# Prologue rework: one merged layer norm for the query tokens, first-context statistics and half of its fp16 split moved to VectorE, fp16 halves of the tokens moved to GpSimd

A Trainium2 kernel in raw Bass, reviewed for correctness before it was run.

## The reference

~~~python
import numpy as np
import jax
import jax.numpy as jnp
def _softmax(x, axis=-1):
    return jax.nn.softmax(x, axis=axis)
def _gelu(x):
    return jax.nn.gelu(x, approximate=True)
def _silu(x):
    return jax.nn.silu(x)
def _sigmoid(x):
    return jax.nn.sigmoid(x)
def _layernorm(x, axis=-1, eps=1e-05):
    m = jnp.mean(x, axis=axis, keepdims=True)
    v = jnp.var(x, axis=axis, keepdims=True)
    return (x - m) / jnp.sqrt(v + eps)
def _scatter_add(tgt, idx, src, axis=0):
    return tgt.at[idx].add(src)
def _segment_sum(src, seg, n):
    return jax.ops.segment_sum(src, seg, n)
kernel_name = 'mk_flamingo_gated_d1_seqx_r8_e6acc1'
def setup_inputs(seed: int=0):
    np.random.seed(seed)
    _w = jnp.asarray
    def _rec_inputs():
        import jax
        import jax.numpy as jnp
        _rk = jax.random.key(seed)
        x = -0.000125 + 0.9999 * jax.random.normal(jax.random.fold_in(_rk, 1), (16, 56, 128), jnp.float32)
        _lenS = 56 - jax.random.randint(jax.random.fold_in(_rk, 7), (16,), 0, max(1, 56 // 4) + 1, jnp.int32)
        _lenS2 = 1500 - jax.random.randint(jax.random.fold_in(_rk, 8), (16,), 0, max(1, 1500 // 4) + 1, jnp.int32)
        _ctx_1024P = jax.random.normal(jax.random.fold_in(_rk, 11), (16, 16, 128), jnp.float32)
        _ctx_1024c = jax.random.dirichlet(jax.random.fold_in(_rk, 511), 0.3 * jnp.ones((16,), jnp.float32), (16, 1500))
        _ctx_1024t = jnp.einsum('bsk,bkd->bsd', _ctx_1024c, _ctx_1024P)
        _ctx_1024t = _ctx_1024t * jax.lax.rsqrt(jnp.mean(jnp.square(_ctx_1024t)) + 1e-12) * 0.953939
        ctx_1024 = -0.000514642 + 1.00011 * (_ctx_1024t + 0.3 * jax.random.normal(jax.random.fold_in(_rk, 611), (16, 1500, 128), jnp.float32))
        _validS = jnp.arange(56)[None, :] < _lenS[:, None]
        _validS2 = jnp.arange(1500)[None, :] < _lenS2[:, None]
        _causal = jnp.tril(jnp.ones((56, 56), dtype=bool))
        mask_BxS2_bf1 = jnp.ones((16, 1500), dtype=bool)
        _g = jax.random.normal(jax.random.fold_in(_rk, 9001), (2, 1), jnp.float32)
        _g = jnp.sign(_g) * jnp.maximum(jnp.abs(_g), 1.0) + (_g == 0) * 1.0
        g_xattn = _g[0]
        g_ffn = _g[1]
        return (x, ctx_1024, mask_BxS2_bf1, g_xattn, g_ffn)
    x, ctx_1024, mask_BxS2_bf1, g_xattn, g_ffn = _rec_inputs()
    def _L0_xattn_setup():
        import jax, jax.numpy as jnp
        import numpy as np
        EPS = 1e-06
        NUM_HEADS = 16
        DIM_HEADS = 64
        def _ln(x, scale, bias):
            mu = jnp.mean(x, axis=-1, keepdims=True)
            var = jnp.mean(jnp.square(x - mu), axis=-1, keepdims=True)
            return (x - mu) * jax.lax.rsqrt(var + EPS) * scale + bias
        key = jax.random.key(seed)
        ks = jax.random.split(key, 8)
        b, n, m, dim, ctx_dim = (8, 512, 32, 128, 128)
        inner = NUM_HEADS * DIM_HEADS
        x = jax.random.normal(ks[0], (b, n, dim), dtype=jnp.float32)
        context = jax.random.normal(ks[1], (b, m, ctx_dim), dtype=jnp.float32)
        mask = jnp.ones((b, m), dtype=bool)
        Wq = jax.random.normal(ks[2], (dim, inner), dtype=jnp.float32) / np.sqrt(dim)
        Wkv = jax.random.normal(ks[3], (ctx_dim, 2 * inner), dtype=jnp.float32) / np.sqrt(ctx_dim)
        null_kv = jax.random.normal(ks[4], (2, DIM_HEADS), dtype=jnp.float32)
        Wo = jax.random.normal(ks[5], (inner, dim), dtype=jnp.float32) / np.sqrt(inner)
        return {'x': x, 'context': context, 'mask': mask, 'ln1_s': jnp.ones((dim,), jnp.float32), 'ln1_b': jnp.zeros((dim,), jnp.float32), 'lnc_s': jnp.ones((ctx_dim,), jnp.float32), 'lnc_b': jnp.zeros((ctx_dim,), jnp.float32), 'Wq': Wq, 'Wkv': Wkv, 'null_kv': null_kv, 'Wo': Wo, 'lno_s': jnp.ones((dim,), jnp.float32), 'lno_b': jnp.zeros((dim,), jnp.float32)}
    _L0_xattn_all = _L0_xattn_setup()
    _L0_xattn_in = {k: v for k, v in _L0_xattn_all.items() if k in ('ln1_s', 'ln1_b', 'lnc_s', 'lnc_b', 'Wq', 'Wkv', 'null_kv', 'Wo', 'lno_s', 'lno_b')}
    del _L0_xattn_all
    def _L0_ffn_setup():
        import jax, jax.numpy as jnp
        import numpy as np
        B, S, H, F, E = (4, 256, 128, 512, 8)
        key = jax.random.key(seed)
        ks = jax.random.split(key, 8)
        s = 1.0 / np.sqrt(H)
        sf = 1.0 / np.sqrt(F)
        return {'x': jax.random.normal(ks[0], (B, S, H), jnp.float32), 'wr': jax.random.uniform(ks[1], (H, E), jnp.float32, -s, s), 'br': jax.random.uniform(ks[2], (E,), jnp.float32, -s, s), 'w1': jax.random.uniform(ks[3], (E, H, F), jnp.float32, -s, s), 'b1': jax.random.uniform(ks[4], (E, F), jnp.float32, -s, s), 'w2': jax.random.uniform(ks[5], (E, F, H), jnp.float32, -sf, sf), 'b2': jax.random.uniform(ks[6], (E, H), jnp.float32, -sf, sf)}
    _L0_ffn_all = _L0_ffn_setup()
    _L0_ffn_in = {k: v for k, v in _L0_ffn_all.items() if k in ('wr', 'br', 'w1', 'b1', 'w2', 'b2')}
    del _L0_ffn_all
    return {'x': x, 'ctx_1024': ctx_1024, 'mask_BxS2_bf1': mask_BxS2_bf1, 'g_xattn': g_xattn, 'g_ffn': g_ffn, 'L0_xattn_ln1_s': _L0_xattn_in['ln1_s'], 'L0_xattn_ln1_b': _L0_xattn_in['ln1_b'], 'L0_xattn_lnc_s': _L0_xattn_in['lnc_s'], 'L0_xattn_lnc_b': _L0_xattn_in['lnc_b'], 'L0_xattn_Wq': _L0_xattn_in['Wq'], 'L0_xattn_Wkv': _L0_xattn_in['Wkv'], 'L0_xattn_null_kv': _L0_xattn_in['null_kv'], 'L0_xattn_Wo': _L0_xattn_in['Wo'], 'L0_xattn_lno_s': _L0_xattn_in['lno_s'], 'L0_xattn_lno_b': _L0_xattn_in['lno_b'], 'L0_ffn_wr': _L0_ffn_in['wr'], 'L0_ffn_br': _L0_ffn_in['br'], 'L0_ffn_w1': _L0_ffn_in['w1'], 'L0_ffn_b1': _L0_ffn_in['b1'], 'L0_ffn_w2': _L0_ffn_in['w2'], 'L0_ffn_b2': _L0_ffn_in['b2']}
def reference(x, ctx_1024, mask_BxS2_bf1, g_xattn, g_ffn, L0_xattn_ln1_s, L0_xattn_ln1_b, L0_xattn_lnc_s, L0_xattn_lnc_b, L0_xattn_Wq, L0_xattn_Wkv, L0_xattn_null_kv, L0_xattn_Wo, L0_xattn_lno_s, L0_xattn_lno_b, L0_ffn_wr, L0_ffn_br, L0_ffn_w1, L0_ffn_b1, L0_ffn_w2, L0_ffn_b2):
    import jax
    import jax.numpy as jnp
    def _L0_xattn_ref(x, context, mask, ln1_s, ln1_b, lnc_s, lnc_b, Wq, Wkv, null_kv, Wo, lno_s, lno_b):
        import jax, jax.numpy as jnp
        import numpy as np
        EPS = 1e-06
        NUM_HEADS = 16
        DIM_HEADS = 64
        def _ln(x, scale, bias):
            mu = jnp.mean(x, axis=-1, keepdims=True)
            var = jnp.mean(jnp.square(x - mu), axis=-1, keepdims=True)
            return (x - mu) * jax.lax.rsqrt(var + EPS) * scale + bias
        b, n, _ = x.shape
        h, d = (NUM_HEADS, DIM_HEADS)
        scale = h ** (-0.5)
        xn = _ln(x, ln1_s, ln1_b)
        cn = _ln(context, lnc_s, lnc_b)
        q = xn @ Wq
        kv = cn @ Wkv
        k, v = jnp.split(kv, 2, axis=-1)
        def to_heads(t):
            return t.reshape(t.shape[0], t.shape[1], h, d).transpose(0, 2, 1, 3)
        q, k, v = (to_heads(q), to_heads(k), to_heads(v))
        nk = jnp.broadcast_to(null_kv[0], (b, h, 1, d))
        nv = jnp.broadcast_to(null_kv[1], (b, h, 1, d))
        k = jnp.concatenate((nk, k), axis=2)
        v = jnp.concatenate((nv, v), axis=2)
        sim = jnp.einsum('bhid,bhjd->bhij', q * scale, k)
        mfull = jnp.pad(mask, ((0, 0), (1, 0)), constant_values=True)[:, None, None, :]
        max_neg = -jnp.finfo(sim.dtype).max
        sim = jnp.where(mfull, sim, max_neg)
        attn = jax.nn.softmax(sim, axis=-1)
        out = jnp.einsum('bhij,bhjd->bhid', attn, v)
        out = out.transpose(0, 2, 1, 3).reshape(b, n, h * d)
        out = out @ Wo
        return _ln(out, lno_s, lno_b)
    def _L0_ffn_ref(x, wr, br, w1, b1, w2, b2):
        import jax, jax.numpy as jnp
        import numpy as np
        B, S, H, F, E = (4, 256, 128, 512, 8)
        scores = jnp.einsum('bsh,he->bse', x, wr) + br
        expert_id = jnp.argmax(scores, axis=-1)
        h = jnp.einsum('bsh,ehf->ebsf', x, w1) + b1[:, None, None, :]
        h = jax.nn.gelu(h, approximate=False)
        y = jnp.einsum('ebsf,efh->ebsh', h, w2) + b2[:, None, None, :]
        one_hot = jax.nn.one_hot(expert_id, E, dtype=x.dtype)
        out = jnp.einsum('ebsh,bse->bsh', y, one_hot)
        return out
    x = x + jnp.tanh(g_xattn[0]) * _L0_xattn_ref(_layernorm(x, axis=-1), ctx_1024, mask_BxS2_bf1, L0_xattn_ln1_s, L0_xattn_ln1_b, L0_xattn_lnc_s, L0_xattn_lnc_b, L0_xattn_Wq, L0_xattn_Wkv, L0_xattn_null_kv, L0_xattn_Wo, L0_xattn_lno_s, L0_xattn_lno_b)
    x = x + jnp.tanh(g_ffn[0]) * _L0_ffn_ref(_layernorm(x, axis=-1), L0_ffn_wr, L0_ffn_br, L0_ffn_w1, L0_ffn_b1, L0_ffn_w2, L0_ffn_b2)
    return x
_drawn_inputs = setup_inputs
def setup_inputs(seed=0):
    import zlib
    import numpy as np
    out = dict(_drawn_inputs(seed))
    spreads = {'L0_xattn_ln1_s': (1.0, 0.2),
     'L0_xattn_ln1_b': (0.0, 0.1),
     'L0_xattn_lnc_s': (1.0, 0.2),
     'L0_xattn_lnc_b': (0.0, 0.1),
     'L0_xattn_lno_s': (1.0, 0.2),
     'L0_xattn_lno_b': (0.0, 0.1)}
    factors = {'L0_xattn_null_kv': 3.369, 'L0_ffn_b1': 4.16, 'L0_ffn_b2': 2.95}
    for name, (base, spread) in spreads.items():
        noise = np.random.default_rng([zlib.crc32(name.encode()), seed]).standard_normal(out[name].shape)
        drawn = base * np.exp(spread * noise) if base else spread * noise
        out[name] = jnp.asarray(drawn.astype(out[name].dtype))
    for name, factor in factors.items():
        out[name] = (out[name] * factor).astype(out[name].dtype)
    return out
~~~

## The kernel before

This version passed the check below.

Parts that the change does not touch are left out, as marked.

~~~python
import concourse.bass as bass
from concourse import mybir
from contextlib import ExitStack
def gated_cross_attention_moe_kernel(nc, x, ctx, mask, cols, rows, Wq, Wkv, Wo, wr, w1, b1, w2, b2,
                                     ident_f32, ident_f16, out):
    fp32, fp16 = mybir.dt.float32, mybir.dt.float16
    ALU = mybir.AluOpType
    ACT = mybir.ActivationFunctionType
    AX = mybir.AxisListType.X
    B, NQ, D = x.shape
    NKEY = ctx.shape[1]
    INNER = Wq.shape[1]
    H = 16
    DH = INNER // H
    NP = H // 2
    E, _, F = w1.shape
    FC = F // 128
    NC = 12
    CK = NKEY // NC
    R = H * NQ
    HR = R // 2
    RT = R // 128
    KB = NKEY // 3
    NMX = 3 * RT
    TT = 2 * NQ
    NT = B // 2
    NTOK = B * NQ
    GT = NT // 2
    NG = 2
    GTOK = GT * TT
    HC = NC // 2
    PB = 4
    ATT_SCALE = float(H) ** -0.5
    W_SCALE = 64.0
    SHIFT = 10 * 0.6931471805599453
    MASKED = 60000.0
    MASK_BIAS = 1.0e37
    TP = CK + 1
# ... lines 39 to 41 left out
    r_dram = nc.dram_tensor("r_scratch", (2, R), fp32, kind="Internal").ap()
    es = ExitStack()
    with es:
        def sb(name, shape, dt=fp32):
            return es.enter_context(nc.sbuf_tensor(name, shape, dt))
        def sem(name):
            return es.enter_context(nc.semaphore(name))
# ... lines 49 to 56 left out
        PP = sb("PP", [128, 2, PB, R], fp16)
# ... lines 58 to 68 left out
        M = sb("M", [D, H, D])
# ... lines 70 to 88 left out
        T = sb("T", [D, D])
# ... lines 90 to 101 left out
        NH = 2 * FC * GTOK
# ... lines 103 to 108 left out
        WvT = sb("WvT", [128, NP, D])
        x_s = sb("x_s", [TT, NT, D])
        y_s = sb("y_s", [TT, NT, D])
        xn = sb("xn", [TT, NT, D])
        st8 = sb("st8", [TT, NT, 6])
        mu8 = sb("mu8", [TT, NT])
        rs8 = sb("rs8", [TT, NT])
        t81 = sb("t81", [TT, NT])
        t82 = sb("t82", [TT, NT])
        xT = sb("xT", [D, NTOK])
        xTh = sb("xTh", [D, NTOK], fp16)
        xTl = sb("xTl", [D, NTOK], fp16)
        wr_s = sb("wr_s", [D, E])
        b1_s = sb("b1_s", [E * FC, 128])
        b1T = sb("b1T", [128, E * FC])
        b2_s = sb("b2_s", [E, D])
        sc = sb("sc", [TT, NT, E])
        scm = sb("scm", [TT, NT])
        eqm = sb("eqm", [TT, NT, E])
        erow = sb("erow", [TT, E])
        esel = sb("esel", [TT, NT])
        oneh = sb("oneh", [TT, NT, E])
        onehs = sb("onehs", [TT, NT, E])
        onehT = sb("onehT", [E, NT, TT])
        wst = sb("wst", [D, 2, 2, F])
        wh = sb("wh", [128, E, 2, F], fp16)
        wl = sb("wl", [128, E, 2, F], fp16)
        moe = sb("moe", [TT, NT, D])
        b2s = sb("b2s", [TT, GT, D])
        S = es.enter_context(nc.psum_tensor("S", [128, 4, 512], fp32))
        A = es.enter_context(nc.psum_tensor("A", [128, 2, 512], fp32))
        X = es.enter_context(nc.psum_tensor("X", [128, 2, 512], fp32))
        Xh = X[:, :, :].bitcast(fp16)
        XT = [Xh[:, i, 0:HC * TP].rearrange("p (c k) -> p c k", k=TP) for i in range(2)]
# ... lines 143 to 150 left out
        ld_m = sem("ld_m")
        mask_ready = sem("mask_ready")
        ld_ctx = [sem("ld_ctx_even"), sem("ld_ctx_odd")]
        ld_f = sem("ld_f")
# ... lines 155 to 160 left out
        dve_step = sem("dve_step")
        pool_step = sem("pool_step")
        pool_gate = sem("pool_gate")
        sp_gate = sem("sp_gate")
        const_ready = sem("const_ready")
        t_ready = sem("t_ready")
        wt_ready = sem("wt_ready")
        wt_copied = sem("wt_copied")
        fold_k = sem("fold_k")
        fold_v = sem("fold_v")
        g_ready = sem("g_ready")
        ghi_done = sem("ghi_done")
        glo_done = sem("glo_done")
        m_ready = sem("m_ready")
        m_copied = sem("m_copied")
        c0_small = sem("c0_small")
        z0_done = sem("z0_done")
        nv_ready = sem("nv_ready")
        x1_done = sem("x1_done")
        x8_stats = sem("x8_stats")
        x8_small = sem("x8_small")
        xt_in = sem("xt_in")
        xt_ready = sem("xt_ready")
        xt_copied = sem("xt_copied")
        sim_done = sem("sim_done")
        hi_done = sem("hi_done")
        e_done = sem("e_done")
        lo_done = sem("lo_done")
        pv_done = sem("pv_done")
        a_copied = sem("a_copied")
        zt_ready = sem("zt_ready")
# ... lines 192 to 204 left out
        slot_done = sem("slot_done")
        stats_done = sem("stats_done")
        zc_done = sem("zc_done")
        mb_done = sem("mb_done")
        split1_done = sem("split1_done")
        split2h_done = sem("split2h_done")
        split2_done = sem("split2_done")
        r_done = sem("r_done")
        an_done = sem("an_done")
# ... lines 214 to 220 left out
        sc_copied = sem("sc_copied")
        xhl_done = sem("xhl_done")
        oneh_done = sem("oneh_done")
        ohT_ready = sem("ohT_ready")
# ... lines 225 to 253 left out
        EXPERTS_SPLIT = {0: (0, 1), 1: (2, 3), B - 2: (4, 5), B - 1: (6, 7)}
        EXPERTS_LOADED = {0: (2, 3), 1: (4, 5), B - 2: (6, 7)}
# ... lines 256 to 260 left out
        STEADY = [flags(4), flags(5)]
# ... lines 262 to 273 left out
        def _(sp):
            sp.dma_start(x_s[:, :, :], x_v).then_inc(ld_x, 16)
            sp.dma_start(Wq_s, Wq).then_inc(ld_wq, 16)
            sp.dma_start(raw[:, 0], ctx_v[0]).then_inc(ld_ctx[0], 16)
# ... lines 278 to 298 left out
            def body(b, p, f):
                if f["load"]:
                    wait_ge(zc_done, b + 2)
                    wait_ge(stats_done, b + 2)
                    sp.dma_start(raw[:, 1 - p], ctx_v[b + 3]).then_inc(ld_ctx[1 - p], 16)
                if f["tail"]:
# ... lines 305 to 324 left out
            sp.wait_ge(r_done, b - 1)
            sp.dma_start(S7[:, :], Af[0:1, :].rearrange("o (r t) -> o r t", t=RT)).then_inc(s7_in, 16)
            sp.wait_ge(r_done, b)
            sp.dma_start(r_dram[0, :].rearrange("(r t) -> r t", t=RT), R7[:, :]).then_inc(r_out, 16)
            sp.wait_ge(r_out, 16 * b)
            sp.wait_ge(an_done, b - 1)
            sp.dma_start(Rb[:, :], r_dram[0:1, :].partition_broadcast(128)).then_inc(rb_in, 16)
            for g in range(NG):
                sp.wait_ge(fin_done, g + 1)
                sp.dma_start(out_v[:, g * GT:(g + 1) * GT, :], xn[:, g * GT:(g + 1) * GT, :]).then_inc(out_done, 16)
            sp.wait_ge(out_done, 16 * NG)
        @block.gpsimd
        def _(pool):
            wait_ge = waiter(pool, pool_gate)
            ch = Chain(pool_step, wait_ge)
            def ln_small(s, m, r, t1, t2, eps, done=None):
                n = m.shape[1]
                ch.link(pool.tensor_tensor(t1, s[:, :, 1], s[:, :, 4], ALU.add))
                ch.link(pool.tensor_scalar(m, t1, 0.5, 0.0, ALU.mult, ALU.add))
                ch.link(pool.tensor_tensor(t1, s[:, :, 1], s[:, :, 4], ALU.subtract))
                ch.link(pool.tensor_tensor(t2, t1, t1, ALU.mult))
                ch.link(pool.tensor_scalar(t1, t2, D / 4.0, float(D) * eps, ALU.mult, ALU.add))
                ch.link(pool.tensor_tensor(t2, s[:, :, 2], s[:, :, 5], ALU.add))
                ch.link(pool.tensor_tensor(t2, t1, t2, ALU.add))
                ch.link(pool.tensor_scalar(t1, t2, 1.0 / D, 0.0, ALU.mult, ALU.add))
                ins = pool.tensor_tensor(r, t1, mhalf[0:m.shape[0], 0:n], ALU.pow)
                ins.then_inc(done, 1) if done else ch.link(ins)
            def wide(v):
                return v.unsqueeze(2).broadcast_to([CK, NC, D])
            def znorm():
                ln_small(st[:, :, :], mu[:, :], rs[:, :], tmp1[:, :], tmp2[:, :], 1e-6)
            def centre(p):
                ins = pool.tensor_tensor(zf[:, :, :], raw[:, p], wide(mu[:, :]), ALU.subtract)
                ins.then_inc(zc_done, 1)
                return ins
            def scale():
                ch.link(pool.tensor_tensor(zf[:, :, :], zf[:, :, :], wide(rs[:, :]), ALU.mult))
            def split(n, p, c0, done, hi_done=None):
                cols = mcol[:, n, c0:c0 + HC] if isinstance(n, int) else \
                    mcol[:, :, :].rearrange("p b c -> p (b c)")[:, bass.ds(n * NC + c0, HC)]
                ch.link(pool.tensor_copy(zh[:, p, c0:c0 + HC, 0], cols))
                hi, lo, z = zh[:, p, c0:c0 + HC, 1:D], zl[:, p, c0:c0 + HC, 1:D], zf[:, c0:c0 + HC, 1:D]
                ins = pool.tensor_scalar(hi, z, 1.0, 0.0, ALU.mult, ALU.add)
                if hi_done:
                    ins.then_inc(hi_done, 1)
                    wait_ge(hi_done, n + 1)
                else:
                    ch.link(ins)
                pool.tensor_tensor(lo, z, hi, ALU.subtract).then_inc(done, 1)
            def split_expert(e):
                w = wst[:, e % 2]
                pool.wait_ge(ld_we[e % 2], 32 * (e // 2 + 1))
                ch.link(pool.tensor_scalar(w, w, W_SCALE, 0.0, ALU.mult, ALU.add))
                ch.link(pool.tensor_scalar(wh[:, e], w, 1.0, 0.0, ALU.mult, ALU.add))
                pool.tensor_tensor(wl[:, e], w, wh[:, e], ALU.subtract).then_inc(wsplit, 1)
            pool.memset(mhalf[:, :], -0.5)
            pool.memset(zl[:, :, :, 0:1], 0.0)
            for e in range(E):
                pool.memset(erow[:, e:e + 1], float(e - E))
            ch.link(pool.memset(rowmask[:, :], 1.0 / W_SCALE))
            ch.link(pool.memset(rowmask[0:1, :], 0.0))
            ch.link(pool.memset(rowbias[:, :], 0.0))
            ch.link(pool.memset(rowbias[0:1, :], -1.0))
            pool.memset(T[0:1, :], 0.0).then_inc(const_ready, 1)
            def ln_tiles(i, eps, n):
                pool.wait_ge(x8_stats, i + 1)
                ln_small(st8[:, 0:n, :], mu8[:, 0:n], rs8[:, 0:n], t81[:, 0:n], t82[:, 0:n], eps, x8_small)
            ln_tiles(0, 1e-5, NT)
            pool.wait_ge(stats_done, 1)
            ln_small(st[:, :, :], mu[:, :], rs[:, :], tmp1[:, :], tmp2[:, :], 1e-6, c0_small)
            ln_tiles(1, 1e-6, NT)
            pool.wait_ge(mask_ready, 1)
            pool.wait_ge(z0_done, 1)
            split(0, 0, 0, split1_done)
            split(0, 0, HC, split2_done, split2h_done)
            pool.tensor_copy(mb[:, 0, :], mbias[:, 0, :]).then_inc(mb_done, 1)
            def body(b, p, f):
                if f["prep"] and f["main"]:
                    if f["tail"]:
                        wait_ge(pv_done, NC * b)
                        wait_ge(e_done, NC * b)
                    split(b + 1, 1 - p, HC, split2_done, split2h_done)
                    rows = mbias[:, b + 1, :] if isinstance(b, int) else \
                        mbias[:, :, :].rearrange("p b c -> p (b c)")[:, bass.ds((b + 1) * NC, NC)]
                    pool.tensor_copy(mb[:, 1 - p, :], rows).then_inc(mb_done, 1)
                if f["znext"]:
                    wait_ge(stats_done, b + 3)
                    znorm()
                    wait_ge(split2_done, b + 2)
                    centre(p)
                    wait_ge(zc_done, b + 3)
                    scale()
                    if f["main"]:
                        wait_ge(pv_done, NC * b + HC)
                    split(b + 2, p, 0, split1_done)
                if f["group"]:
                    ln_tiles(2, 1e-6, GT)
                    ln_tiles(3, 1e-5, GT)
                if f["tail"]:
                    wait_ge(rb_in, 16 * b)
                    if f["b_ge2"] and p == 1:
                        wait_ge(y_ready, b - 1)
                    pool.tensor_tensor(An[:, :, 1 - p, :], Af[:, :].rearrange("d (h n) -> d h n", n=NQ),
                                       Rb[:, :].rearrange("d (h n) -> d h n", n=NQ), ALU.mult).then_inc(an_done, 1)
                for e in f["wexp"]:
                    split_expert(e)
            LN_STEPS = 9
            PER = 1 + LN_STEPS + 1 + 2
            for b in (-1, 0, 1):
                body(b, b % 2, flags(b))
            n0 = ch.n
            with pool.Fori(2, B - 3, 2) as i:
                ch.base, ch.n = PER * i - 2 * PER + n0, 0
                body(i, 0, STEADY[0])
                assert ch.n == PER
                body(i + 1, 1, STEADY[1])
                assert ch.n == 2 * PER
            ch.base, ch.n = 0, n0 + (B - 4) * PER
            for b in (B - 2, B - 1):
                body(b, b % 2, flags(b))
            b = B
            wait_ge(rb_in, 16 * b)
            pool.tensor_tensor(An[:, :, 1, :], Af[:, :].rearrange("d (h n) -> d h n", n=NQ),
                               Rb[:, :].rearrange("d (h n) -> d h n", n=NQ), ALU.mult).then_inc(an_done, 1)
            ln_tiles(4, 1e-6, GT)
            pool.wait_ge(x8_small, 5)
            ts = slice(GT, NT)
            y, x1, xn1 = y_s[:, ts, :], x_s[:, ts, :], xn[:, ts, :]
            def tiles(v):
                return v.unsqueeze(2).broadcast_to([TT, GT, D])
            def features(v):
                return v.unsqueeze(1).broadcast_to([TT, GT, D])
            pool.wait_ge(tanh_done, 1)
            ch.link(pool.tensor_tensor(y, y, tiles(mu8[:, 0:GT]), ALU.subtract))
            ch.link(pool.tensor_tensor(y, y, tiles(rs8[:, 0:GT]), ALU.mult))
            ch.link(pool.tensor_tensor(y, y, features(lno_s), ALU.mult))
            ch.link(pool.tensor_tensor(y, y, features(lno_b), ALU.add))
            ch.link(pool.tensor_tensor(y, y, tiles(gates[:, 0:1].broadcast_to([TT, GT])), ALU.mult))
            pool.tensor_tensor(x1, x1, y, ALU.add).then_inc(x1_done, 1)
            ln_tiles(5, 1e-5, GT)
            pool.wait_ge(x8_small, 6)
            ch.link(pool.tensor_tensor(xn1, x1, tiles(mu8[:, 0:GT]), ALU.subtract))
            pool.tensor_tensor(xn1, xn1, tiles(rs8[:, 0:GT]), ALU.mult).then_inc(xt_in, 1)
            pool.wait_ge(xt_copied, 4)
            ch.link(pool.tensor_scalar(xTh[:, GTOK:NTOK], xT[:, GTOK:NTOK], 1.0, 0.0, ALU.mult, ALU.add))
            pool.tensor_tensor(xTl[:, GTOK:NTOK], xT[:, GTOK:NTOK], xTh[:, GTOK:NTOK], ALU.subtract).then_inc(xhl_done, 1)
        @block.scalar
        def _(act):
            act.dma_start(cols_s[:, :], cols).then_inc(ld_cols, 16)
            act.dma_start(idf[:, :], ident_f32).then_inc(ld_idf, 16)
            act.dma_start(idh[:, :], ident_f16).then_inc(ld_idh, 16)
            for s in range(6):
                dst = (WqT, WkT, WvT)[s // 2]
                act.wait_ge(wt_ready, s + 1)
                act.activation(dst[:, 4 * (s % 2):4 * (s % 2) + 4, :].rearrange("p t d -> p (t d)"),
                               X[:, s % 2, :], ACT.Copy, scale=ATT_SCALE * W_SCALE if s < 2 else 1.0).then_inc(wt_copied, 1)
            for s in range(4):
                h0 = 8 * (s // 2) + s % 2
                act.wait_ge(g_ready, s + 1)
                act.activation(Gh[:, h0:h0 + 7:2, :], S[:, s, :].rearrange("p (t d) -> p t d", d=D),
                               ACT.Copy).then_inc(ghi_done, 1)
            def xt_copy(i, scale, bias):
                act.wait_ge(xt_ready, i + 1)
                act.activation(xT[:, (i % 2) * GTOK:(i % 2 + 1) * GTOK], (A[:, i] if i < 2 else X[:, 1])[:, 0:GTOK],
                               ACT.Identity, scale=scale, bias=bias).then_inc(xt_copied, 1)
            act.wait_ge(ld_cols, 16)
            xt_copy(0, ln1_s, ln1_b)
            xt_copy(1, ln1_s, ln1_b)
            def exps(b, c, p, between=None):
                k = c % PB
                s = S[0:CK, 2 * (c % 2):2 * (c % 2) + 2, 0:HR]
                act.wait_ge(sim_done, NC * b + c + 1)
                if not (isinstance(b, int) and NC * b + c < PB):
# ... lines 498 to 510 left out
            def zt_copy(nb, p, j):
                dst, done = ((zTh, zth_copied), (zTl, ztl_copied))[j % 2]
                c0 = HC * CK * (j // 2)
                act.wait_ge(zt_ready, 4 * nb + j + 1)
                act.activation(dst[:, p, c0:c0 + HC * CK].rearrange("p (c k) -> p c k", k=CK),
                               XT[j % 2][:, :, 0:CK], ACT.Copy).then_inc(done, 1)
            def queries(n, p, j):
                query_hi(n, p, j, X[:, j, 0:HR])
# ... lines 519 to 527 left out
            def body(b, p, f):
# ... lines 529 to 531 left out
                for c in range(NC):
                    if (f["main"] and c + 2 < NC) or (f["prep"] and c + 2 >= NC):
                        exps(*ahead(b, c), p if c + 2 < NC else np_,
                             (lambda: shifts(nb, np_)) if c == 9 and f["main"] and f["prep"] else
                             (lambda j=c - 10: queries(b + 2, p, j)) if between(c) else None)
                    if c >= 10 and f["znext"] and not between(c):
                        queries(b + 2, p, c - 10)
# ... lines 539 to 572 left out
            def hidden(g):
                n, f = divmod(g, FC)
                s = S[:, g % 4, 0:GTOK]
                act.wait_ge(h_ready, g + 1)
                act.activation(s, s, ACT.Gelu, scale=1.0 / W_SCALE,
# ... lines 578 to 582 left out
            def one_hot_copy(g):
                act.wait_ge(ohT_ready, g + 1)
                act.activation(onehT[:, g * GT:(g + 1) * GT, :].rearrange("e t n -> e (t n)"), X[0:E, 1, 0:GTOK],
                               ACT.Copy).then_inc(ohT_copied, 1)
            def bias2_copy(g):
# ... lines 588 to 604 left out
        def _(dve):
            ch = Chain(dve_step, dve.wait_ge)
            def stats(dst, src, n, done):
                for c in range(n):
                    ins = dve.bn_stats(dst[:, c, :], src[:, c, :])
                ins.then_inc(done, 1)
            def wide8(v, n=NT):
                return v.unsqueeze(2).broadcast_to([TT, n, D])
            def wide12(v):
                return v.unsqueeze(2).broadcast_to([CK, NC, D])
            def apply_norm(i, dst, src, n, done):
                dve.wait_ge(x8_small, i + 1)
                ch.link(dve.tensor_tensor(dst, src, wide8(mu8[:, 0:n], n), ALU.subtract))
                ins = dve.tensor_tensor(dst, dst, wide8(rs8[:, 0:n], n), ALU.mult)
                ch.link(ins) if done is None else ins.then_inc(done, 1)
            def build_t():
                dve.wait_ge(const_ready, 1)
                dve.wait_ge(ld_cols, 16)
                dve.wait_ge(ld_idf, 16)
                ch.link(dve.tensor_scalar(T[:, :], idf[:, :], lnc_s, None, ALU.mult))
                ch.link(dve.tensor_scalar(T[0:1, :], T[0:1, :], 0.0, lnc_s[0:1, :], ALU.mult, ALU.subtract))
                ch.link(dve.tensor_copy(T[:, 0:1], lnc_b))
                dve.tensor_copy(nvrep[:, :], nv_c.broadcast_to([128, TT])).then_inc(t_ready, 1)
            def mask_columns():
                dve.wait_ge(ld_m, 16)
                ch.link(dve.tensor_copy(maskf[:, :, :], mask_s[:, :, :]))
                ch.link(dve.tensor_scalar(mbias[:, :, :], maskf[:, :, :], 1.0, MASK_BIAS, ALU.subtract, ALU.mult))
                dve.tensor_scalar(mcol[:, :, :], maskf[:, :, :], 1.0 - MASKED, MASKED, ALU.mult,
                                  ALU.add).then_inc(mask_ready, 1)
            def g_low(s):
                h0 = 8 * (s // 2) + s % 2
                dve.wait_ge(ghi_done, s + 1)
                dve.tensor_tensor(Gl[:, h0:h0 + 7:2, :], S[:, s, :].rearrange("p (t d) -> p t d", d=D),
                                  Gh[:, h0:h0 + 7:2, :], ALU.subtract).then_inc(glo_done, 1)
            def halves_hi(i):
                cs = slice((i % 2) * GTOK, (i % 2 + 1) * GTOK)
                dve.wait_ge(xt_copied, i + 1)
                ch.link(dve.tensor_copy(xTh[:, cs], xT[:, cs]))
            def halves_lo(i):
                cs = slice((i % 2) * GTOK, (i % 2 + 1) * GTOK)
                dve.tensor_tensor(xTl[:, cs], xT[:, cs], xTh[:, cs], ALU.subtract).then_inc(xhl_done, 1)
            dve.wait_ge(ld_x, 16)
            stats(st8, x_s, NT, x8_stats)
            build_t()
            dve.wait_ge(ld_ctx[0], 16)
            stats(st, raw[:, 0], NC, stats_done)
            apply_norm(0, xn[:, :, :], x_s[:, :, :], NT, None)
            stats(st8, xn, NT, x8_stats)
            mask_columns()
            dve.wait_ge(wt_copied, 4)
            dve.tensor_scalar(WkT[:, :, 0], WkT[:, :, 0], -1.0, nk_c, ALU.mult, ALU.add).then_inc(fold_k, 1)
            dve.wait_ge(c0_small, 1)
            dve.tensor_tensor(zf[:, :, :], raw[:, 0], wide12(mu[:, :]), ALU.subtract).then_inc(zc_done, 1)
            dve.wait_ge(zc_done, 1)
            dve.tensor_tensor(zf[:, :, :], zf[:, :, :], wide12(rs[:, :]), ALU.mult).then_inc(z0_done, 1)
            apply_norm(1, xn[:, :, :], xn[:, :, :], NT, xt_in)
            for i in range(2):
                g_low(i)
            dve.wait_ge(wt_copied, 6)
            dve.tensor_scalar(WvT[:, :, 0], WvT[:, :, 0], nv_c, None, ALU.subtract).then_inc(fold_v, 1)
            for i in range(2):
                halves_hi(i)
                halves_lo(i)
            for i in range(2, 4):
                g_low(i)
            dve.wait_ge(ld_ctx[1], 16)
            stats(st, raw[:, 1], NC, stats_done)
            def residual(g, step):
                ts = slice(g * GT, (g + 1) * GT)
                y = y_s[:, ts, :]
                if step == 0:
                    dve.wait_ge(x8_small, 2 * g + 3)
                    ch.link(dve.tensor_tensor(y, y, wide8(mu8[:, 0:GT], GT), ALU.subtract))
                if step == 1:
                    ch.link(dve.tensor_tensor(y, y, wide8(rs8[:, 0:GT], GT), ALU.mult))
                if step == 2:
                    ch.link(dve.tensor_tensor(y, y, lno_s.unsqueeze(1).broadcast_to([TT, GT, D]), ALU.mult))
                if step == 3:
                    ch.link(dve.tensor_tensor(y, y, lno_b.unsqueeze(1).broadcast_to([TT, GT, D]), ALU.add))
                if step == 4:
                    dve.wait_ge(tanh_done, 1)
                    ch.link(dve.scalar_tensor_tensor(x_s[:, ts, :], y, gates[:, 0:1], x_s[:, ts, :], ALU.mult, ALU.add))
                if step == 5:
                    stats(st8, x_s[:, ts, :], GT, x8_stats)
            def tokens(g, step):
                ts = slice(g * GT, (g + 1) * GT)
                if step == 0:
                    dve.wait_ge(x8_small, 2 * g + 4)
                    ch.link(dve.tensor_tensor(xn[:, ts, :], x_s[:, ts, :], wide8(mu8[:, 0:GT], GT), ALU.subtract))
                else:
                    dve.tensor_tensor(xn[:, ts, :], xn[:, ts, :], wide8(rs8[:, 0:GT], GT), ALU.mult).then_inc(xt_in, 1)
            def route(g, step):
                ts = slice(g * GT, (g + 1) * GT)
                scg, eq, oh = sc[:, ts, :], eqm[:, ts, :], oneh[:, ts, :]
                erow_w = erow[:, :].unsqueeze(1).broadcast_to([TT, GT, E])
                if step == 0:
                    dve.wait_ge(sc_ready, g + 1)
                    dve.tensor_tensor(scg, X[0:TT, 1, 0:GT * E].rearrange("p (t e) -> p t e", e=E),
                                      br_r.unsqueeze(1).broadcast_to([TT, GT, E]), ALU.add).then_inc(sc_copied, 1)
                    dve.wait_ge(sc_copied, g + 1)
                    ch.link(dve.reduce_max(scm[:, ts], scg, AX))
                    ch.link(dve.tensor_tensor(eq, scg, scm[:, ts].unsqueeze(2).broadcast_to([TT, GT, E]), ALU.is_equal))
                else:
                    ch.link(dve.tensor_tensor(eq, eq, erow_w, ALU.mult))
                    ch.link(dve.tensor_reduce(esel[:, ts], eq, AX, ALU.min))
                    ch.link(dve.tensor_tensor(oh, erow_w, esel[:, ts].unsqueeze(2).broadcast_to([TT, GT, E]), ALU.is_equal))
                    dve.tensor_scalar(onehs[:, ts, :], oh, 1.0 / W_SCALE, None, ALU.mult).then_inc(oneh_done, 1)
            def sub(b, c):
                k = c % PB
                dve.wait_ge(hi_done, NC * b + c + 1)
                dve.tensor_tensor(Pl[:, k, :].rearrange("p (a r) -> p a r", a=2),
                                  S[0:CK, 2 * (c % 2):2 * (c % 2) + 2, 0:HR],
                                  Ph[:, k, :].rearrange("p (a r) -> p a r", a=2), ALU.subtract).then_inc(lo_done, 1)
            def reciprocals(b):
                dve.wait_ge(s7_in, 16 * (b + 1))
                dve.wait_ge(p0_done, b + 1)
                pb = b_par[0]
                ch.link(dve.tensor_tensor(tot7[:, :], S7[:, :], P07[:, pb, :], ALU.add))
                dve.reciprocal(R7[:, :], tot7[:, :]).then_inc(r_done, 1)
            b_par = [0]
            def take_y(b, bank):
# ... lines 726 to 728 left out
                v = dst[:, lo_:lo_ + D] if isinstance(b, int) else dst[:, bass.ds(lo_, D)]
                dve.tensor_tensor(v, X[0:TT, bank, 0:D], NVb[:, :], ALU.add).then_inc(y_done, 2)
            def queries(n, p, j, banks=X):
                dve.wait_ge(null_done, 2 * n + j + 1)
                dve.scalar_tensor_tensor(ql[:, p, j * HR:(j + 1) * HR], banks[:, j, 0:HR], rowmask[:, 0:1],
                                         qh[:, p, j * HR:(j + 1) * HR], ALU.mult,
                                         ALU.subtract).then_inc(qlo_done, 1)
            def zt_copy(nb, p, j):
                dst, done = ((zTh, zth_copied), (zTl, ztl_copied))[j % 2]
                c0 = HC * CK * (j // 2)
                dve.wait_ge(zt_ready, 4 * nb + j + 1)
                dve.tensor_copy(dst[:, p, c0:c0 + HC * CK].rearrange("p (c k) -> p c k", k=CK),
                                XT[j % 2][:, :, 0:CK]).then_inc(done, 1)
            def a_copy(b, b_ge1):
                dve.wait_ge(pv_done, NC * b + NC)
# ... lines 744 to 746 left out
            def context_stats(n, p, ks, ld_value):
# ... lines 748 to 750 left out
                for k in ks:
                    ins = dve.bn_stats(st[:, k, :], raw[:, p, k, :])
                if ks[-1] == NC - 1:
                    ins.then_inc(stats_done, 1)
            def reduce(nb, j):
                blk, t = divmod(j, RT)
                dve.wait_ge(mx_ready, NMX * nb + j + 1)
                dve.reduce_max(mx3[:, t, blk:blk + 1], X[:, j % 2, 0:KB], AX).then_inc(mx_red, 1)
            def body(b, p, f):
                nb, np_ = b + 1, 1 - p
                for c in range(NC):
                    j0 = 3 * (c - 2)
                    maxima = f["prep"] and 2 <= c <= 8
                    if maxima and c == 3:
                        dve.wait_ge(null_in, 16 * (nb + 1))
                        dve.tensor_scalar(null7s[:, :], null7[:, :], SHIFT - 1.0, None, ALU.add).then_inc(ns_done, 1)
                    if maxima:
                        reduce(nb, j0)
# ... lines 769 to 771 left out
                    if c == 9 and f["prep"]:
                        dve.wait_ge(mx_red, NMX * (nb + 1))
                        dve.wait_ge(ns_done, nb + 1)
                        ch.link(dve.tensor_reduce(negm[:, :], mx3[:, :, :], AX, ALU.max, negate=True))
                        dve.scalar_tensor_tensor(mneg[:, :], negm[:, :], SHIFT - 2.0, null7s[:, :], ALU.add,
                                                 ALU.min).then_inc(mneg_done, 1)
                        dve.wait_ge(mneg_done, nb + 1)
                        if f["prev"]:
                            dve.wait_ge(p0_done, nb)
                        dve.scalar_tensor_tensor(t7[:, :], mneg[:, :], 1.0, null7[:, :], ALU.add,
                                                 ALU.subtract).then_inc(t7_done, 1)
                    if c == NC - 1 and f["main"] and f["prep"]:
                        a_copy(b, f["tail"])
# ... lines 785 to 787 left out
                    if c == 9 and f["load"]:
                        context_stats(b + 3, 1 - p, range(HC), 16 * ((b - p) // 2 + 2 + p) if isinstance(b, int)
                                      else (b - p) * 8 + 32 + 16 * p)
                    zts = f["main"] and f["prep"]
# ... lines 792 to 807 left out
                    if f["group"]:
                        if c == 0:
                            dve.wait_ge(y_done, NT)
                            stats(st8, y_s[:, 0:GT, :], GT, x8_stats)
                        if 2 <= c <= 4:
# ... lines 813 to 842 left out
            YB = [A[0:TT, 0, 0:D], A[0:TT, 1, 0:D], X[0:TT, 0, 0:D]]
            def gather(n, t):
# ... lines 845 to 850 left out
                else:
                    dve.wait_ge(ye_done, k - GT + 1)
                    dve.scalar_tensor_tensor(moe[:, tile, :], YB[k % 3], onehs[:, tile, e:e + 1], moe[:, tile, :],
                                             ALU.mult, ALU.add).then_inc(ye_done, 1)
            def low(g):
                n, f = divmod(g, FC)
                dve.wait_ge(gh_done, g + 1)
                dve.tensor_tensor(gl[n % 2][:, f, :], S[:, g % 4, 0:GTOK], gh[:, n % 2, f, :],
                                  ALU.subtract).then_inc(gl_done, 1)
            def finish(g):
                ts = slice(g * GT, (g + 1) * GT)
                dve.wait_ge(ye_done, GT * E * (g + 1))
                dve.wait_ge(b2_copied, g + 1)
                dve.tensor_tensor(moe[:, ts, :], moe[:, ts, :], b2s[:, :, :], ALU.add).then_inc(moe_fin, 1)
                dve.wait_ge(moe_fin, g + 1)
                dve.scalar_tensor_tensor(xn[:, ts, :], moe[:, ts, :], gates[:, 1:2], x_s[:, ts, :], ALU.mult,
                                         ALU.add).then_inc(fin_done, 1)
            for g in range(NG * E * FC):
                if g == 2:
# ... lines 870 to 891 left out
        def _(pe):
# ... lines 893 to 922 left out
            def transpose_tokens(i, t0, bank):
                pe.wait_ge(xt_in, i + 1)
                for t in range(GT):
                    ins = pe.transpose(bank[:, t * TT:(t + 1) * TT], xn[:, t0 + t, :], idf[0:TT, 0:TT])
# ... lines 927 to 929 left out
            def value_step(k):
                if k < 16:
                    s, i = divmod(k, 4)
                    if i == 0:
                        pe.wait_ge(*((xt_copied, s + 1) if s < 2 else (m_copied, s - 1)))
                    ins = head_product(s, i, WvT, Wo_s, A[:, s % 2, :])
                    if i == 3:
# ... lines 937 to 998 left out
            def aux(b, p, c, part, f):
# ... lines 1000 to 1007 left out
                if c == 1 and part < 2 and f["main"]:
                    pe.wait_ge((split2h_done, split2_done)[part], nb + 1)
                    pe.wait_ge((zth_copied, ztl_copied)[part], 2 * nb + 1)
                    zt(nb, np_, 2 + part)
# ... lines 1012 to 1073 left out
            def route(g):
                pe.wait_ge(xt_copied, g + 3)
                for t in range(GT):
                    tile = g * GT + t
# ... lines 1078 to 1089 left out
            def up(g):
# ... lines 1091 to 1096 left out
                if f == 0:
                    pe.wait_ge(wsplit, e + 1)
                    pe.wait_ge(xhl_done, 3 + n // E)
                xs = slice((n // E) * GTOK, (n // E + 1) * GTOK)
                for i, (w, xx) in enumerate(((wh, xTh), (wh, xTl), (wl, xTh))):
# ... lines 1102 to 1104 left out
            YB = [A[0:TT, 0, 0:D], A[0:TT, 1, 0:D], X[0:TT, 0, 0:D]]
# ... lines 1106 to 1124 left out
            zt(0, 0, 1)
            pe.wait_ge(split2_done, 1)
            pe.wait_ge(zth_copied, 1)
            zt(0, 0, 2)
# ... lines 1129 to 1132 left out
            for k in range(4):
                value_step(k)
            pe.wait_ge(xhl_done, 2)
            pe.wait_ge(glo_done, 4)
            queries(0, 0, 0, False, S[:, 2:4, :])
            queries(0, 0, 1, False, S[:, 2:4, :])
            iterate(pe, body, B - 2)
            LEAD = FC + 1
# ... lines 1141 to 1161 left out
_INS = ['Wq', 'Wkv', 'Wo', 'wr', 'w1', 'b1', 'w2', 'b2']
def kernel(**inputs):
# ... lines 1164 to 1169 left out
    def give(name, a):
        arrays[name] = a
        args.append(nc.dram_tensor(name, a.shape, _mybir.dt.from_np(a.dtype), kind="ExternalInput").ap())
# ... lines 1173 to 1176 left out
    give("cols_dram", _np.stack([inputs["L0_xattn_lnc_s"], inputs["L0_xattn_lnc_b"], inputs["L0_xattn_ln1_s"],
                                 inputs["L0_xattn_ln1_b"], _np.tile(nk, 2), _np.tile(nv, 2)], axis=1))
# ... lines 1179 to 1185 left out
    args.append(nc.dram_tensor("out_dram", (16, 56, 128), _mybir.dt.float32, kind="ExternalOutput").ap())
# ... lines 1187 to 1190 left out
~~~

## The change

The change shortens the work before the main loop. The two successive layer norms on x are folded into one, using the closed form (x−m)/sqrt((1+e2)·v + e1·e2), so one statistics pass and one normalisation disappear. VectorE now computes the variance and mean of the first context block itself and leaves only the power −0.5 to GpSimd. The second half of the first fp16 split goes to VectorE, and the hi/lo halves of the transposed tokens go to GpSimd, so the two engines work side by side.

~~~diff
--- before.py
+++ after.py
@@ -172,9 +172,10 @@
         ghi_done = sem("ghi_done")
         glo_done = sem("glo_done")
         m_ready = sem("m_ready")
         m_copied = sem("m_copied")
-        c0_small = sem("c0_small")
+        c0_var = sem("c0_var")
+        c0_rs = sem("c0_rs")
         z0_done = sem("z0_done")
         nv_ready = sem("nv_ready")
         x1_done = sem("x1_done")
         x8_stats = sem("x8_stats")
@@ -336,18 +337,18 @@
         @block.gpsimd
         def _(pool):
             wait_ge = waiter(pool, pool_gate)
             ch = Chain(pool_step, wait_ge)
-            def ln_small(s, m, r, t1, t2, eps, done=None):
+            def ln_small(s, m, r, t1, t2, eps, done=None, gain=1.0):
                 n = m.shape[1]
                 ch.link(pool.tensor_tensor(t1, s[:, :, 1], s[:, :, 4], ALU.add))
                 ch.link(pool.tensor_scalar(m, t1, 0.5, 0.0, ALU.mult, ALU.add))
                 ch.link(pool.tensor_tensor(t1, s[:, :, 1], s[:, :, 4], ALU.subtract))
                 ch.link(pool.tensor_tensor(t2, t1, t1, ALU.mult))
                 ch.link(pool.tensor_scalar(t1, t2, D / 4.0, float(D) * eps, ALU.mult, ALU.add))
                 ch.link(pool.tensor_tensor(t2, s[:, :, 2], s[:, :, 5], ALU.add))
                 ch.link(pool.tensor_tensor(t2, t1, t2, ALU.add))
-                ch.link(pool.tensor_scalar(t1, t2, 1.0 / D, 0.0, ALU.mult, ALU.add))
+                ch.link(pool.tensor_scalar(t1, t2, gain / D, 0.0, ALU.mult, ALU.add))
                 ins = pool.tensor_tensor(r, t1, mhalf[0:m.shape[0], 0:n], ALU.pow)
                 ins.then_inc(done, 1) if done else ch.link(ins)
             def wide(v):
                 return v.unsqueeze(2).broadcast_to([CK, NC, D])
@@ -385,19 +386,24 @@
             ch.link(pool.memset(rowmask[0:1, :], 0.0))
             ch.link(pool.memset(rowbias[:, :], 0.0))
             ch.link(pool.memset(rowbias[0:1, :], -1.0))
             pool.memset(T[0:1, :], 0.0).then_inc(const_ready, 1)
-            def ln_tiles(i, eps, n):
+            def ln_tiles(i, eps, n, gain=1.0):
                 pool.wait_ge(x8_stats, i + 1)
-                ln_small(st8[:, 0:n, :], mu8[:, 0:n], rs8[:, 0:n], t81[:, 0:n], t82[:, 0:n], eps, x8_small)
-            ln_tiles(0, 1e-5, NT)
-            pool.wait_ge(stats_done, 1)
-            ln_small(st[:, :, :], mu[:, :], rs[:, :], tmp1[:, :], tmp2[:, :], 1e-6, c0_small)
-            ln_tiles(1, 1e-6, NT)
+                ln_small(st8[:, 0:n, :], mu8[:, 0:n], rs8[:, 0:n], t81[:, 0:n], t82[:, 0:n], eps, x8_small, gain)
+            e1, e2 = 1e-5, 1e-6
+            ln_tiles(0, e1 * e2 / (1 + e2), NT, 1 + e2)
+            pool.wait_ge(c0_var, 1)
+            pool.tensor_tensor(rs[:, :], tmp1[:, :], mhalf[0:CK, 0:NC], ALU.pow).then_inc(c0_rs, 1)
+            def halves(i, cs):
+                pool.wait_ge(xt_copied, i + 1)
+                ch.link(pool.tensor_scalar(xTh[:, cs], xT[:, cs], 1.0, 0.0, ALU.mult, ALU.add))
+                pool.tensor_tensor(xTl[:, cs], xT[:, cs], xTh[:, cs], ALU.subtract).then_inc(xhl_done, 1)
+            halves(0, slice(0, GTOK))
+            halves(1, slice(GTOK, NTOK))
             pool.wait_ge(mask_ready, 1)
             pool.wait_ge(z0_done, 1)
             split(0, 0, 0, split1_done)
-            split(0, 0, HC, split2_done, split2h_done)
             pool.tensor_copy(mb[:, 0, :], mbias[:, 0, :]).then_inc(mb_done, 1)
             def body(b, p, f):
                 if f["prep"] and f["main"]:
                     if f["tail"]:
@@ -417,10 +423,10 @@
                     if f["main"]:
                         wait_ge(pv_done, NC * b + HC)
                     split(b + 2, p, 0, split1_done)
                 if f["group"]:
-                    ln_tiles(2, 1e-6, GT)
-                    ln_tiles(3, 1e-5, GT)
+                    ln_tiles(1, 1e-6, GT)
+                    ln_tiles(2, 1e-5, GT)
                 if f["tail"]:
                     wait_ge(rb_in, 16 * b)
                     if f["b_ge2"] and p == 1:
                         wait_ge(y_ready, b - 1)
@@ -445,10 +451,10 @@
             b = B
             wait_ge(rb_in, 16 * b)
             pool.tensor_tensor(An[:, :, 1, :], Af[:, :].rearrange("d (h n) -> d h n", n=NQ),
                                Rb[:, :].rearrange("d (h n) -> d h n", n=NQ), ALU.mult).then_inc(an_done, 1)
-            ln_tiles(4, 1e-6, GT)
-            pool.wait_ge(x8_small, 5)
+            ln_tiles(3, 1e-6, GT)
+            pool.wait_ge(x8_small, 4)
             ts = slice(GT, NT)
             y, x1, xn1 = y_s[:, ts, :], x_s[:, ts, :], xn[:, ts, :]
             def tiles(v):
                 return v.unsqueeze(2).broadcast_to([TT, GT, D])
@@ -460,15 +466,13 @@
             ch.link(pool.tensor_tensor(y, y, features(lno_s), ALU.mult))
             ch.link(pool.tensor_tensor(y, y, features(lno_b), ALU.add))
             ch.link(pool.tensor_tensor(y, y, tiles(gates[:, 0:1].broadcast_to([TT, GT])), ALU.mult))
             pool.tensor_tensor(x1, x1, y, ALU.add).then_inc(x1_done, 1)
-            ln_tiles(5, 1e-5, GT)
-            pool.wait_ge(x8_small, 6)
+            ln_tiles(4, 1e-5, GT)
+            pool.wait_ge(x8_small, 5)
             ch.link(pool.tensor_tensor(xn1, x1, tiles(mu8[:, 0:GT]), ALU.subtract))
             pool.tensor_tensor(xn1, xn1, tiles(rs8[:, 0:GT]), ALU.mult).then_inc(xt_in, 1)
-            pool.wait_ge(xt_copied, 4)
-            ch.link(pool.tensor_scalar(xTh[:, GTOK:NTOK], xT[:, GTOK:NTOK], 1.0, 0.0, ALU.mult, ALU.add))
-            pool.tensor_tensor(xTl[:, GTOK:NTOK], xT[:, GTOK:NTOK], xTh[:, GTOK:NTOK], ALU.subtract).then_inc(xhl_done, 1)
+            halves(3, slice(GTOK, NTOK))
         @block.scalar
         def _(act):
             act.dma_start(cols_s[:, :], cols).then_inc(ld_cols, 16)
             act.dma_start(idf[:, :], ident_f32).then_inc(ld_idf, 16)
@@ -647,34 +651,45 @@
             stats(st8, x_s, NT, x8_stats)
             build_t()
             dve.wait_ge(ld_ctx[0], 16)
             stats(st, raw[:, 0], NC, stats_done)
-            apply_norm(0, xn[:, :, :], x_s[:, :, :], NT, None)
-            stats(st8, xn, NT, x8_stats)
-            mask_columns()
+            dve.wait_ge(stats_done, 1)
+            ch.link(dve.tensor_tensor(tmp1[:, :], st[:, :, 1], st[:, :, 4], ALU.subtract))
+            ch.link(dve.tensor_tensor(tmp2[:, :], tmp1[:, :], tmp1[:, :], ALU.mult))
+            ch.link(dve.tensor_scalar(tmp1[:, :], tmp2[:, :], D / 4.0, D * 1e-6, ALU.mult, ALU.add))
+            ch.link(dve.tensor_tensor(tmp2[:, :], st[:, :, 2], st[:, :, 5], ALU.add))
+            ch.link(dve.tensor_tensor(tmp2[:, :], tmp1[:, :], tmp2[:, :], ALU.add))
+            dve.tensor_scalar(tmp1[:, :], tmp2[:, :], 1.0 / D, None, ALU.mult).then_inc(c0_var, 1)
+            ch.link(dve.tensor_tensor(tmp2[:, :], st[:, :, 1], st[:, :, 4], ALU.add))
+            ch.link(dve.tensor_scalar(mu[:, :], tmp2[:, :], 0.5, None, ALU.mult))
+            apply_norm(0, xn[:, :, :], x_s[:, :, :], NT, xt_in)
             dve.wait_ge(wt_copied, 4)
             dve.tensor_scalar(WkT[:, :, 0], WkT[:, :, 0], -1.0, nk_c, ALU.mult, ALU.add).then_inc(fold_k, 1)
-            dve.wait_ge(c0_small, 1)
             dve.tensor_tensor(zf[:, :, :], raw[:, 0], wide12(mu[:, :]), ALU.subtract).then_inc(zc_done, 1)
+            mask_columns()
             dve.wait_ge(zc_done, 1)
+            dve.wait_ge(c0_rs, 1)
             dve.tensor_tensor(zf[:, :, :], zf[:, :, :], wide12(rs[:, :]), ALU.mult).then_inc(z0_done, 1)
-            apply_norm(1, xn[:, :, :], xn[:, :, :], NT, xt_in)
-            for i in range(2):
-                g_low(i)
+            dve.wait_ge(z0_done, 1)
+            dve.wait_ge(mask_ready, 1)
+            ch.link(dve.tensor_copy(zh[:, 0, HC:NC, 0], mcol[:, 0, HC:NC]))
+            dve.tensor_copy(zh[:, 0, HC:NC, 1:D], zf[:, HC:NC, 1:D]).then_inc(split2h_done, 1)
+            dve.wait_ge(split2h_done, 1)
+            dve.tensor_tensor(zl[:, 0, HC:NC, 1:D], zf[:, HC:NC, 1:D], zh[:, 0, HC:NC, 1:D],
+                              ALU.subtract).then_inc(split2_done, 1)
             dve.wait_ge(wt_copied, 6)
             dve.tensor_scalar(WvT[:, :, 0], WvT[:, :, 0], nv_c, None, ALU.subtract).then_inc(fold_v, 1)
             for i in range(2):
-                halves_hi(i)
-                halves_lo(i)
+                g_low(i)
             for i in range(2, 4):
                 g_low(i)
             dve.wait_ge(ld_ctx[1], 16)
             stats(st, raw[:, 1], NC, stats_done)
             def residual(g, step):
                 ts = slice(g * GT, (g + 1) * GT)
                 y = y_s[:, ts, :]
                 if step == 0:
-                    dve.wait_ge(x8_small, 2 * g + 3)
+                    dve.wait_ge(x8_small, 2 * g + 2)
                     ch.link(dve.tensor_tensor(y, y, wide8(mu8[:, 0:GT], GT), ALU.subtract))
                 if step == 1:
                     ch.link(dve.tensor_tensor(y, y, wide8(rs8[:, 0:GT], GT), ALU.mult))
                 if step == 2:
@@ -688,9 +703,9 @@
                     stats(st8, x_s[:, ts, :], GT, x8_stats)
             def tokens(g, step):
                 ts = slice(g * GT, (g + 1) * GT)
                 if step == 0:
-                    dve.wait_ge(x8_small, 2 * g + 4)
+                    dve.wait_ge(x8_small, 2 * g + 3)
                     ch.link(dve.tensor_tensor(xn[:, ts, :], x_s[:, ts, :], wide8(mu8[:, 0:GT], GT), ALU.subtract))
                 else:
                     dve.tensor_tensor(xn[:, ts, :], xn[:, ts, :], wide8(rs8[:, 0:GT], GT), ALU.mult).then_inc(xt_in, 1)
             def route(g, step):
~~~

## The check

The check is the build for the chip, then a run in the instruction-level simulator with its race detector on. The run must end, and the outputs must be finite and agree with the reference within bounds. The ways it can end:

A. it passes
B. a data race: two accesses to the same memory (SBUF, PSUM or DRAM) that nothing orders, a PSUM bank conflict among them
C. a semaphore race: a wait that different increments can meet, or an increment or clear that is not ordered with a wait and can change what the wait sees
D. deadlock or hang: instructions wait on each other for ever, whether the build finds the cycle, the simulator stops, or the run times out
E. NaN or inf turns up in an output or on the way
F. wrong values: finite, but they differ from the reference by more than the check allows
G. a read of memory that was never written or still holds another tile's data, or an access out of bounds
H. the build refuses the kernel: no space, an operand or instruction that the hardware rules do not allow, or a check of the builder such as low-precision accumulation
I. the chip stops the program with an error

## The review, before the run

**Merged norm.** After the first norm the mean is 0 and the variance is v/(v+e1). The second norm therefore gives (x−m)/sqrt(v + e2·(v+e1)). `ln_small` forms (v+eps)·gain with eps = e1·e2/(1+e2) and gain = 1+e2, which is the same expression. ln1 scale and bias are still applied in `xt_copy`. Safe.

**x8_stats / x8_small.** One producer and one consumer step are gone. The waits become `ln_tiles(1..4)`, 2g+2 and 2g+3 for g=0 (2, 3), then 4 and 5 on GpSimd. These match five increments of each. `xt_in` still gets one prologue increment.

**Chain counts.** `ln_small` still has eight links plus the last instruction, so PER stays 13. GpSimd's loop base comes from `n0 = ch.n` and absorbs the new prologue links.

**st, mu, rs, tmp1.** All VectorE reads of `st` are linked before `stats(st, raw[:, 1], ...)` overwrites it. GpSimd reads `tmp1` after `c0_var`, and VectorE reads `rs` after `c0_rs`. GpSimd's first `znorm` rewrites mu, rs, tmp1 and tmp2 only after `pool.wait_ge(z0_done, 1)`. Safe.

**zf, zh, zl for block 0.** The halves are disjoint in the chunk index: GpSimd writes 0:HC and VectorE writes HC:NC. VectorE waits for `z0_done`, `mask_ready` and `split2h_done` before the dependent reads. GpSimd's `centre` at b=−1 overwrites zf after `wait_ge(split2_done, 1)`, now a real cross-engine wait. The memset of `zl[..., 0:1]` precedes `const_ready`, which VectorE awaited in `build_t`, so `split2_done` still carries it to TensorE.

**Semaphores with two incrementing engines.** GpSimd's first increments of split2h/split2 come in body 0, after it waited for VectorE's `split2_done` in body −1. For `xhl_done`, GpSimd gives 1 and 2. VectorE gives 3 only after `xt_copied` reaches 3, downstream of TensorE's wait for 2. Ordered.

**xT, xTh, xTl.** Each half waits for `xt_copied`, and TensorE waits for `xhl_done` 2 before queries. Later rewrites follow TensorE.

**Cycles.** GpSimd now waits for `xt_copied` 2 before `split(0,0,0)`. That needs ScalarE's G copies, TensorE's G products (fold_k, earlier on VectorE) and the token transposes (`xt_in`, earlier on VectorE). It would deadlock only if TensorE issued `zt(0,0,0)` before those. That part of TensorE's prologue is not shown. ScalarE's order, G copies and then both `xt_copy` calls, suggests transposes come first. VectorE's later waits, `wt_copied` 6 and `ghi_done`, need nothing from itself further on, and `fold_v` precedes `g_low`.

**Least trusted place: tmp2 on VectorE.** `dve.tensor_scalar(tmp1[:, :], tmp2[:, :], 1.0 / D, None, ...).then_inc(c0_var, 1)` reads tmp2. The next instruction, `ch.link(dve.tensor_tensor(tmp2[:, :], st[:, :, 1], st[:, :, 4], ALU.add))`, overwrites it with no `dve.wait_ge(c0_var, 1)` between. It is a write-after-read between neighbours on one strict-FIFO engine. The Trainium skill's VectorE page ("DVE Perf Modes") reports the missing-semaphore hazard for same-engine read-after-write, where the consumer sees stale data. Here the earlier instruction streams its input ahead of the later one, so values are safe. A detector that demands a semaphore for every conflicting pair would report it. The kernel elsewhere waits even for such cases (`wait_ge(split2_done, b + 2)` before `centre`), so this is a genuine doubt.

**Rest.** Operand forms are all used elsewhere in the kernel. Buffers are written before they are read, and the fp32-to-fp16 roundings are unchanged. One extra semaphore is negligible.

Chances: A 0.53, B 0.28, C 0.04, D 0.08, E 0.01, F 0.03, G 0.01, H 0.01, I 0.01.

Forecast: A

## The result

The version failed with a data race.

~~~text
RaceCondition: Single-core race (core 0)
WRITE(tmp2) without proper synchronization with prior op READ(tmp2) which is DVE instruction #30, but this WRITE is only synchronized with DVE instructions through #29.
Prior Instruction I-1750 : DVE TensorScalarPtr wait:S[dve_step]>=8 out=[dt.float32@tmp1_set:[[12, 125], [1, 12]]] in=[dt.float32@tmp2_set:[[12, 125], [1, 12]], 0.0078125] op0=AluOpType.mult reverse0=False op1=AluOpType.bypass reverse1=False apply_transpose=False is_tensor_scalar_addr=False is_scalar_tensor_tensor=False is_tensor_tensor_scan=False negate_second_output=False  update:S[c0_var]++1
Current Instruction I-1751 : DVE TensorTensor out=[dt.float32@tmp2_set:[[12, 125], [1, 12]]] in=[dt.float32@st_set+1:[[72, 125], [6, 12]], dt.float32@st_set+4:[[72, 125], [6, 12]]] op=AluOpType.add  update:S[dve_step]++1
~~~

## The repair

A later version passed the same check. Against the failing version:

~~~diff
--- before.py
+++ after.py
@@ -653,20 +653,20 @@
             dve.wait_ge(ld_ctx[0], 16)
             stats(st, raw[:, 0], NC, stats_done)
             dve.wait_ge(stats_done, 1)
             ch.link(dve.tensor_tensor(tmp1[:, :], st[:, :, 1], st[:, :, 4], ALU.subtract))
             ch.link(dve.tensor_tensor(tmp2[:, :], tmp1[:, :], tmp1[:, :], ALU.mult))
             ch.link(dve.tensor_scalar(tmp1[:, :], tmp2[:, :], D / 4.0, D * 1e-6, ALU.mult, ALU.add))
             ch.link(dve.tensor_tensor(tmp2[:, :], st[:, :, 2], st[:, :, 5], ALU.add))
             ch.link(dve.tensor_tensor(tmp2[:, :], tmp1[:, :], tmp2[:, :], ALU.add))
             dve.tensor_scalar(tmp1[:, :], tmp2[:, :], 1.0 / D, None, ALU.mult).then_inc(c0_var, 1)
-            ch.link(dve.tensor_tensor(tmp2[:, :], st[:, :, 1], st[:, :, 4], ALU.add))
-            ch.link(dve.tensor_scalar(mu[:, :], tmp2[:, :], 0.5, None, ALU.mult))
+            ch.link(dve.tensor_tensor(mu[:, :], st[:, :, 1], st[:, :, 4], ALU.add))
+            ch.link(dve.tensor_scalar(mu[:, :], mu[:, :], 0.5, None, ALU.mult))
             apply_norm(0, xn[:, :, :], x_s[:, :, :], NT, xt_in)
             dve.wait_ge(wt_copied, 4)
             dve.tensor_scalar(WkT[:, :, 0], WkT[:, :, 0], -1.0, nk_c, ALU.mult, ALU.add).then_inc(fold_k, 1)
             dve.tensor_tensor(zf[:, :, :], raw[:, 0], wide12(mu[:, :]), ALU.subtract).then_inc(zc_done, 1)
             mask_columns()
             dve.wait_ge(zc_done, 1)
             dve.wait_ge(c0_rs, 1)
             dve.tensor_tensor(zf[:, :, :], zf[:, :, :], wide12(rs[:, :]), ALU.mult).then_inc(z0_done, 1)
             dve.wait_ge(z0_done, 1)
~~~

## Why

The fault is a write-after-read on `tmp2` between two neighbouring VectorE instructions. The first is `dve.tensor_scalar(tmp1[:, :], tmp2[:, :], 1.0 / D, None, ALU.mult).then_inc(c0_var, 1)`, which reads `tmp2`. The second is `ch.link(dve.tensor_tensor(tmp2[:, :], st[:, :, 1], st[:, :, 4], ALU.add))`, which writes it. No wait stands between them.

The numbers in the message can be counted out from the VectorE prologue:
- `stats(st8, x_s, NT, x8_stats)` issues 8 `bn_stats`, instructions 1 to 8.
- `build_t()` issues 4 instructions, 9 to 12, of which three are linked. That puts `dve_step` at 3.
- `stats(st, raw[:, 0], NC, stats_done)` issues 12, instructions 13 to 24.
- The five linked variance steps are 25 to 29, and `dve_step` reaches 8.
- The `tensor_scalar` that signals `c0_var` is number 30. It carries `wait:S[dve_step]>=8`, which proves that number 29 has completed.

Number 30 increments only `c0_var`, not `dve_step`. It therefore adds nothing that the chain can wait for, and I-1751 is printed with no wait at all. All that VectorE knows when I-1751 starts is the earlier `dve_step>=8`. This is the tool's "only synchronized with DVE instructions through #29". The detector does not take program order on VectorE as synchronisation, so the write to `tmp2` is unordered against the read.

The old `ln_small` did not have this gap. It computed the mean first, linked every step before its last, and signalled only from that last instruction. The rework put the hand-off in the middle of the sequence, so that GpSimd could start the power early. It then reused a scratch tile directly after that hand-off.

The repair changes two lines. The sum now goes to `mu` (`ch.link(dve.tensor_tensor(mu[:, :], st[:, :, 1], st[:, :, 4], ALU.add))`) and the halving is done in place on `mu`. Number 30 touches `tmp1` and `tmp2` only, so the instruction after it shares no written memory with it. The in-place halving follows a linked instruction, so it has a wait. GpSimd's own writes to `mu` come later, after `pool.wait_ge(z0_done, 1)`.

This is a cure: the conflicting access is gone. It also keeps the early hand-off, and VectorE need not wait for number 30 before the add. Both changed lines belong to it; the rest of the printed diff is context.

A `dve.wait_ge(c0_var, 1)` before the add would also order the pair by the same reasoning; not run. The passing run of the repaired version shows that the remainder of the rework meets the check, including the merged norm and the moved splits. The evidence does not show whether the simulated values were wrong in the failing version, because the run stopped at the race.

## On a chip

Nothing shown settles it. The Trainium skill's VectorE page ("DVE Perf Modes") describes a pipeline flush after each instruction, with a next instruction that is not held starting earlier, and measures stale results for a same-engine read-after-write without a semaphore; it reports no measurement of a write-after-read. By inference, number 30 reads its 12 columns ahead of the next instruction's writes, so harm seems unlikely; if it did occur, the first block's variance would be corrupted.

## The review in hindsight

The review found the exact pair, quoted both lines and noted the missing wait, yet forecast a pass with B at 0.28. The step that went wrong is resting the forecast on "Here the earlier instruction streams its input ahead of the later one, so values are safe." That is an argument about the chip's values, and nothing shown refutes it. The check runs a race detector; the review named a detector that would report the pair, yet without evidence took it as more likely that this one would accept FIFO order for a write-after-read.

The code pointed the other way. In `ln_small`, `ch.link(pool.tensor_scalar(m, t1, 0.5, 0.0, ALU.mult, ALU.add))` is linked just before `t1` is overwritten. The review itself cited `wait_ge(split2_done, b + 2)` before `centre`, which on trips where GpSimd does the split guards a same-engine write-after-read on `zf`. A kernel that passed this check paid for such waits, and the new pair was a visible exception. Counting `dve_step` would have shown that nothing after number 29 was covered.

None of the other suspicions came true in the repaired version's passing run; the possible deadlock, which the review left open because that part of TensorE is not shown, was among them.

## What to carry to other kernels

When an instruction in a linked sequence is changed to signal another engine's semaphore in place of the chain's, it no longer advances its own engine's chain, so the chain does not order the next instruction after it. For the next instruction and those after it, up to a wait that covers the signalling one, compare their outputs with everything the signalling instruction reads and writes, and their inputs with what it writes. The detector here reports a same-engine write-after-read even between neighbours on an in-order engine. Writing to a different buffer removes that conflict without adding a wait, but the other accesses to the new buffer must then be checked too.
